# A change to a kernel

A Trainium2 kernel in raw Bass. Each change is traced through the code before it is run; then its result is given, and at the end why.

## The inputs

The reference program's inputs, by name, type and shape:

~~~text
x: float32 [4, 512, 256]
ctx_1024: float32 [4, 512, 256]
fside_BxSxS2_0: float32 [4, 512, 512]
mask_BxSxS2_ik1: int32 [4, 512, 512]
L0_attn_a_param: float32 [256]
L0_attn_w_in: float32 [8, 32, 32]
L0_attn_w_a: float32 [8, 32, 32]
L0_xattn_in_proj_w: float32 [768, 256]
L0_xattn_in_proj_b: float32 [768]
L0_xattn_out_w: float32 [256, 256]
L0_xattn_out_b: float32 [256]
L0_ffn_W_fc: float32 [1024, 256]
L0_ffn_b_fc: float32 [1024]
L0_ffn_A_fc: float32 [16, 256]
L0_ffn_B_fc: float32 [1024, 16]
L0_ffn_W_proj: float32 [256, 1024]
L0_ffn_b_proj: float32 [256]
L0_ffn_A_proj: float32 [16, 1024]
L0_ffn_B_proj: float32 [256, 16]
L1_attn_in_proj_weight: float32 [768, 256]
L1_attn_in_proj_bias: float32 [768]
L1_attn_out_proj_weight: float32 [256, 256]
L1_attn_out_proj_bias: float32 [256]
L1_xattn_wq_k: float32 [256, 256]
L1_xattn_wq_b: float32 [256]
L1_xattn_wk_k: float32 [256, 256]
L1_xattn_wk_b: float32 [256]
L1_xattn_wv_k: float32 [256, 256]
L1_xattn_wv_b: float32 [256]
L1_xattn_wo_k: float32 [256, 256]
L1_xattn_wo_b: float32 [256]
L1_ffn_g1: float32 [256]
L1_ffn_Wq: float32 [256, 256]
L1_ffn_Wdkv: float32 [256, 128]
L1_ffn_Wuk: float32 [128, 256]
L1_ffn_Wuv: float32 [128, 256]
L1_ffn_Wo: float32 [256, 256]
L1_ffn_g2: float32 [256]
L1_ffn_gate_w: float32 [256, 8]
L1_ffn_w1: float32 [8, 256, 512]
L1_ffn_w2: float32 [8, 512, 256]
~~~

## The kernel

This version passes the check below. Parts that the changes do not touch are left out, as marked.

~~~python
import concourse.bass as bass
from concourse import mybir
from contextlib import ExitStack
F32 = mybir.dt.float32
BF16 = mybir.dt.bfloat16
F16 = mybir.dt.float16
I32 = mybir.dt.int32
U32 = mybir.dt.uint32
ALU = mybir.AluOpType
ACT = mybir.ActivationFunctionType
AX = mybir.AxisListType
P = 128
NB, S, D = 4, 512, 256
H, HD = 16, 16
NT = S // P
NC = D // P
G, J = 4, 4
F = 1024
NF = F // P
R = 16
LAT = 128
NE, EH = 8, 512
NH = EH // P
BANK = 512
QSCALE = 0.25
LN_EPS, RMS_EPS = 1e-5, 1e-6
LORA_SCALING = 2.0
QMAX = 127.0
ROUND = 1.5 * 2.0 ** 23
NEG = -998244352.0
LOWEST = -3.0e38
RMAX = bass.bass_isa.ReduceOp.max
Q_PARTS = (0, 0, 1, 1, 0, 2)
K_PARTS = (0, 1, 0, 1, 2, 0)
ROWS = len(Q_PARTS) * HD
Q_SLOPE = ROWS
K_SLOPE = ROWS + 3
LEVEL = ROWS + 6
A_MAX = LEVEL + 6 * (NT - 1)
ALL_ROWS = A_MAX + 3
CLAMP = 8.0
CLAMP_SCALE = 128.0
SLOPES = [2.0 ** (-0.5 * (h + 1)) for h in range(H)]
LEVEL_FROM = {h: 1 if h < 7 else 2 if h < 9 else 3 if h < 10 else NT for h in range(H)}
def clamp_parts(h):
    return 2 if h % 2 == 0 else 1
def clamp_span(h, d):
    bend = CLAMP / SLOPES[h] - d * P
    if d < LEVEL_FROM[h]:
        low = max(r for r in range(-P, P + 1) if r <= bend + 1e-6) + 1
        return ((0, min(P, P - low)), (max(0, low), P)) if low < P else None
    high = min(r for r in range(-P, P + 1) if r >= bend - 1e-6) - 1 if bend > -P else -P
    return ((max(0, -high), P), (0, min(P, P + high))) if high > -P else None
CLAMPED = {}
# ... lines 55 to 62 left out
CLAMP_COLS = _at
PACK = [
# ... lines 65 to 75 left out
PACK_COLS = _at
FFN_AT = PACK_AT["fc"][0]
GATES_END = PACK_AT["l0_qb"][0]
QKV = 3 * NC * D
QKVO = QKV + NC * D
CONST = {"ident": 0, "tri_q": P, "tri_k": 2 * P, "clamp_ident": 3 * P}
CONST_COLS = 4 * P
BATCHES = ((0, 1), (2,), (3,))
FULL = [-(-(2 * S * sum(len(batch) for batch in BATCHES[:k]) - NE * (P - 1)) // P) if k else 0 for k in range(len(BATCHES))]
ALL_TILES = (2 * S * NB - NE) // P + NE
TILES = [upto - done for done, upto in zip(FULL, FULL[1:] + [ALL_TILES])]
REGION = NB * S // P
SPARE = ALL_TILES - 2 * S * NB // P
STORED = NE * REGION + SPARE
FILL = 5
FILLS = STORED // FILL
assert FILLS * FILL == STORED
WEIGHT_SLOTS = 3
KEPT_FROM = 6
SORTS = (1, 2, 2)
PACKED = 8
ROW = D + 2
DUMMY = 2 + ALL_TILES * P
ROUTE, _at = {}, 0
for _name, _n in [("tri", P // 2), ("ones", P // 2), ("numbers", -(-max(TILES) // PACKED) * PACKED), ("powers", PACKED), ("one", NE), ("tile", NE), ("ids", NB * NT), ("unused", ALL_TILES)] + [
# ... lines 101 to 103 left out
ROUTE_COLS = _at
XIN_AT = GATES_END + ROUTE_COLS
assert XIN_AT + 2 * ROW <= PACK_AT["m_lat"][0]
WINDOW, ALIBI, MASKED, CAUSAL = range(4)
UNITS = 4 * NB
QUADS = {WINDOW: 1, ALIBI: NT, MASKED: NT, CAUSAL: NT}
S_BANKS = (0, 1)
T_BANKS = (2, 3, 4)
V_BANK = 5
SIDE_BANKS = (6, 7)
LATE_BANKS = S_BANKS + T_BANKS + (V_BANK,)
PROBS = 3
GROUPED = 2
ROWS_IN, ROWS_OUT = 4, 4
MAXIMA = 4
def kind_of(u):
    return u // NB
def quads(u):
    return QUADS[kind_of(u)]
def seq_of(u):
    return u % NB
def pieces(u):
    return range(0, G, 2)
def piece_of(u, g):
    return max(i for i in pieces(u) if i <= g)
def last_of_piece(u, g):
    return max(i for i in range(G) if piece_of(u, i) == g)
def clamp_column(h, m, d):
    first, end = CLAMPED[h]
    return CLAMP_AT[h] + (m * (end - first) + d - first) * P
def corrections(h, q):
    out = []
    for d in range(*CLAMPED.get(h, (0, 0))):
        if d <= q:
            (lo, hi), _ = clamp_span(h, d)
            out += [((q - d) * P, lo, hi, clamp_column(h, m, d)) for m in range(clamp_parts(h))]
    return out
def key_corrections(h, k):
    runs = []
    for d in range(*CLAMPED.get(h, (0, 0))):
        if k + d < NT:
            _, (lo, hi) = clamp_span(h, d)
            if runs and runs[-1][1] == d * P + lo:
                runs[-1][1] = d * P + hi
            else:
                runs.append([d * P + lo, d * P + hi])
    first = CLAMPED.get(h, (0, 0))[0]
    return [(k * P + lo, k * P + hi, clamp_column(h, m, first) + lo - first * P) for lo, hi in runs for m in range(clamp_parts(h))]
FAMILY = {"RS": "LS", "FS": "LS", "FZ": "RZ"}
FINAL = [[(0, 1, 2, 3)]] * (NB - 1) + [[(0, 1, 2), (3,)]]
NORM_AFTER = {WINDOW: 1, ALIBI: 3, MASKED: 4}
def batch_of(b):
    return [k for k, batch in enumerate(BATCHES) if b in batch][0]
def norm_buffer(n):
    return {0: 3, 2: 0, 5: 0}.get(n, 1)
FIRST_LOADS = {"gates": 1.2, "x0": 2.4, "half": 0.1, "lora": 0.9, "pack": 6.2, "wa": 3.6, "ct": 2.4, "const": 0.6, "x1": 2.4, "k_rows": 0.3,
               "ffn": 9.4, "wo": 1.2, "x2": 2.4, "x3": 2.4}
def streams():
    before, later, ops, score, turned, keys, grouped, values, recips, normal = ([] for _ in range(10))
    context = []
    fills = [("ZF", n) for n in range(FILLS)]
    mask, loads, outs, routes, rows, experts, weights, sums, quant, ffn, kept, added, normed = ([] for _ in range(13))
# ... lines 166 to 224 left out
    tiles = [(k, i) for k, n in enumerate(TILES) for i in range(n)]
    experts += [("EH",) + tiles[0], ("EU",) + tiles[0], ("EH",) + tiles[1]]
    for at in range(1, ALL_TILES):
        up = ("EU",) + tiles[at]
        turn = [("EH",) + tiles[at + 1]] if at + 1 < ALL_TILES else []
        down = [("ED",) + tiles[at - 1]]
        experts += [up] + (turn + down if late(up) else down + turn)
    experts += [("ED",) + tiles[-1]]
    index = [("EI",) + tile for tile in tiles]
    for b in range(NB):
        sums += [("CG", b, v) for v in range(2)]
        added += [("CA", b, t) for t in range(NT)]
        for f in range(len(FINAL[b])):
            normed += [("FS", b, f), ("FZ", b, f), ("SO", b, f)]
    return [first, fills, index, kept, added, normed, ops, turned, values, recips, normal, loads, outs, mask, weights, rows, context, before, later, routes, sums, grouped,
            keys, score, quant, ffn, experts]
SIDE_KINDS = ("LP", "GT", "TR", "LT", "QK", "VP", "OU", "UP", "DN", "HT", "RO", "RB", "EH", "EU", "ED")
FREES_SIDE = {"LP": "ACT", "GT": "ACT", "ZT": "ACT", "TR": "ACT", "LT": "ACT", "UP": "ACT", "HT": "ACT", "EH": "ACT", "ED": "ACT", "RB": "DVE",
              "QK": "DVE", "VP": "DVE", "OU": "DVE", "DN": "DVE", "RO": "DVE", "EU": "DVE"}
def side_items(st):
    if st[0] == "ZT":
        return [st, st]
    return [st] if st[0] in SIDE_KINDS and not (st[0] == "DN" and st[3] > 0) else []
def late(st):
    return st[0] in ("EH", "EU", "ED") and tile_at(*st[1:]) >= KEPT_FROM
def tile_at(k, i):
    return sum(TILES[:k]) + i
def tile_steps(kind, at):
    k = 0
    while at >= TILES[k]:
        at -= TILES[k]
        k += 1
    return (kind, k, at)
def parts_of(st, rings):
    kind, rest = st[0], st[1:]
# ... lines 260 to 268 left out
    def loaded(*names):
        return [(("IN", name), "SP") for name in names]
# ... lines 271 to 280 left out
    if kind in ("WL", "WO"):
# ... lines 282 to 314 left out
        src = {0: (("ZT", b), "ACT"), 1: (("OU", b, 1), "DVE"), 2: (("DN", b, 1, 3), "DVE"), 3: (("OU", NB + b, 1), "DVE"),
               4: (("OU", 2 * NB + b, 1), "DVE")}[n]
# ... lines 317 to 319 left out
        src = (("LZ", b, 4), "ACT") if n == 5 else (("OU", 3 * NB + b, 1), "DVE")
# ... lines 321 to 331 left out
        src = {(0, 1): ("LZ", b, 0), (1, 0): ("LZ", b, 1), (1, 1): ("LZ", b, 2), (2, 1): ("LZ", b, 3), (3, 1): ("RZ", b, 5)}[a, f]
# ... lines 333 to 502 left out
    if kind in ("EW", "EX", "EI", "EH", "EU", "ED"):
        k, i = rest[:2]
        at = tile_at(k, i)
        if kind == "EW":
            room = [(tile_steps(("EU", "ED")[rest[2]], at - WEIGHT_SLOTS), "PE")] if at >= WEIGHT_SLOTS else [(("SX", BATCHES[0][-1], NT - 1), "POOL")]
            return [("SP", 1.1, [(("RB", k), "DVE"), (("V", 3 * NB - 1, G - 1, NT - 1), "PE")] + room, 1.6)]
        if kind == "EI":
            return [("DVE", 0.25, [(("EX", k, i), "SP")])]
        if kind == "EX":
            room = [(tile_steps("EH", at - ROWS_IN), "PE"), (tile_steps("EI", at - ROWS_IN), "DVE")] if at >= ROWS_IN else [(("QK", UNITS - 1, 0, 0), "PE"), (("QK", UNITS - 1, 0, 1), "PE")] if at > 1 else []
            return [("SP", 1.1, [(("SX", BATCHES[k][-1], NT - 1), "POOL")] + room, 0.6)]
        last = [(("S", UNITS - 1, G - 1, NT - 1, J - 1), "DVE"), (("C", UNITS - 1, G - 1), "ACT")] if late(st) else []
        if kind == "EH":
            return [("PE", 0.3, side + last + [(("EX", k, i), "SP")]), ("ACT", 0.4, [(tile_steps("EU", at - 2), "PE")] if at > 1 else [])]
# ... lines 517 to 519 left out
        down = [(("EW", k, i, 1), "SP")] if at < KEPT_FROM else [(("EA", NE - 1), "SP")]
        more = 0.0 if at < KEPT_FROM else 0.8 if at == KEPT_FROM or i % PACKED == 0 else 0.2
        return [("PE", 2 * mm + more, side + last + down + [(("EU", k, i), "DVE")]),
                ("ACT", 0.45, [(tile_steps("ED", at - ROWS_OUT), "POOL")] if at >= ROWS_OUT else [(("QK", UNITS - 1, 1, 0), "PE"), (("QK", UNITS - 1, 1, 1), "PE")] if at > 1 else []), ("POOL", 1.27, [(("EI", k, i), "DVE")], 0.65)]
    if kind == "CG":
        return [("SP", 0.6, [(tile_steps("ED", ALL_TILES - 1 - i), "POOL") for i in range(ROWS_OUT)], 2.6)]
    if kind == "CA":
        b, t = rest
        return [("DVE", 1.0, [(("CG", b, t // 2), "SP")])]
    if kind == "FS":
        b, f = rest
        n = len(FINAL[b][f])
        return [("DVE", 0.2 + 0.5 * n, [(("CA", b, FINAL[b][f][-1]), "DVE")]), ("POOL", 1.04, [])]
    if kind == "FZ":
        b, f = rest
        return [("DVE", 0.35 * len(FINAL[b][f]), [(("FS", b, f), "POOL")])]
    if kind == "SO":
        b, f = rest
        return [("SP", 0.6, [(("FZ", b, f), "DVE")], 0.45 * len(FINAL[b][f]))]
    raise ValueError(kind)
HOP = 0.15
LANDING = 1.9
EXPERTS = ("EW", "EX", "EI", "EH", "EU", "ED", "SX", "CG", "CA")
ATTENTION = ("S", "P", "M", "T", "E", "V", "C", "R", "N", "QK", "SL", "VP", "OP", "OU", "TR", "CL")
LAG = {"IN": 0.3, "CA": 26.5, ("CA", 0): -11.5, ("CA", 1): 8.9, "FS": 8.0, "FZ": 35.3, "SO": 15.8, "OP": -5.3, ("OP", 0): 1.6,
# ... lines 545 to 558 left out
def lag(st):
    if st[0] in ATTENTION:
        return LAG.get(st[0], 0.0) + LAG.get((st[0], kind_of(st[1])), 0.0)
    if st[0] in EXPERTS:
        return LAG.get(st[0], 0.0) + LAG.get((st[0], batch_of(st[1]) if st[0] in ("SX", "CG", "CA") else st[1]), 0.0)
    return LAG.get(st[0], 0.0)
# ... lines 565 to 584 left out
        st = strands[i][heads[i]]
        heads[i] += 1
        at = 0.0
# ... lines 588 to 601 left out
        if st[0] in ("M", "T"):
# ... lines 603 to 608 left out
FILL_MM, FILL_SHARE, FILL_FROM, FILL_UPTO, FILL_WINDOW, FILL_BUSY = 0.056, 0.6, 0.4, 40, 3.4, 0.75
def next_of_rings(order):
    rings, items = {"s": [], "t": [], "side": [], "late": [], "v": []}, []
    for i, st in enumerate(order):
        if st[0] == "S":
            rings["s"].append((i, st))
        elif st[0] in ("M", "T"):
            rings["t"].append((i, st))
        elif st[0] == "V" and st[3] == 0:
            rings["v"].append((i, st))
        elif side_items(st):
            rings["late" if late(st) else "side"] += [(i, item) for item in side_items(st)]
    return rings
def fill(order, ready, pe_runs):
    rings, at = next_of_rings(order), dict.fromkeys(("s", "t", "side", "late", "v"), 0)
# ... lines 624 to 626 left out
    for i, before, begin, end in pe_runs:
# ... lines 628 to 633 left out
        share = sum(max(0.0, min(e, begin) - max(b, begin - FILL_WINDOW)) for b, e in busy[-60:]) / FILL_WINDOW
# ... lines 635 to 656 left out
ORDER = fill(_order, _ready, _runs)
# ... lines 658 to 662 left out
SIDE_ITEMS = [item for st in ORDER if not late(st) for item in side_items(st)]
SIDE_AT = {st: SIDE_ITEMS.index(st) for st in ORDER if side_items(st) and not late(st)}
LATE_ITEMS = [st for st in ORDER if late(st)]
LATE_AT = {st: i for i, st in enumerate(LATE_ITEMS)}
S_ITEMS = [st for st in ORDER if st[0] == "S"]
S_AT = {st: i for i, st in enumerate(S_ITEMS)}
T_ITEMS = [st for st in ORDER if st[0] in ("M", "T")]
T_AT = {st: i for i, st in enumerate(T_ITEMS)}
QUAD_ITEMS = [("V", u, g, s) for u in range(UNITS) for g in range(G) for s in range(quads(u))]
QUAD_AT = {st: i for i, st in enumerate(QUAD_ITEMS)}
NORMS = [st for st in ORDER if st[0] in ("LS", "RS")]
def nth(*st):
    return COUNT[st]
def norm_before(st):
    mine = [x for x in NORMS[:NORMS.index(st)] if norm_buffer(x[2]) == norm_buffer(st[2])]
    return mine[-1] if mine else None
class Tally:
    def __init__(self):
        self.count = 0
    def one(self):
        self.count += 1
        return 1
def decoder(nc, ins, out):
    ctx = ExitStack()
    with ctx:
        def sb(name, shape, dt=F32):
            return ctx.enter_context(nc.sbuf_tensor(name, shape, dt))
        def sem(name):
            return ctx.enter_context(nc.semaphore(name))
# ... lines 692 to 703 left out
        rest = sb("rest", [P, 2, NC, S])
# ... lines 705 to 716 left out
        mp = sb("mp", [P, MAXIMA, NT, 3, J], BF16)
        mrow = [sb(f"mrow{i}", [3 * J, S], BF16) for i in range(2)]
        sq = sb("sq", [P, D], BF16)
        stats = sb("stats", [P, 4, NT, 6])
        mv = sb("mv", [P, 4, NT, 2])
        ve = sb("ve", [P, 4, NT])
        rstd = sb("rstd", [P, 4, NT])
        shift = sb("shift", [P, 4, NT])
        half = sb("half", [P, NT])
        small = sb("small", [P, 24])
        logit = sb("logit", [P, 4, NT * NE])
# ... lines 728 to 731 left out
        share = sb("share", [P, 2, NB, NT])
        of_tile = sb("of_tile", [P, sum(TILES)], U32)
        row_of = sb("row_of", [P, sum(TILES)], U32)
        expert_of = sb("expert_of", [P, sum(TILES)])
        dest = sb("dest", [P, sum(TILES)], U32)
        goal = sb("goal", [P, sum(TILES)])
        held = sb("held", [P, NE])
        taken = sb("taken", [P, NE])
        packed = sb("packed", [P, len(BATCHES), -(-max(TILES) // PACKED)], U32)
        ps = ctx.enter_context(nc.psum_tensor("ps", [P, 8 * BANK], F32))
        def values(u, t, h):
            return va[u % 2][:, t, (HD + 1) * h:(HD + 1) * h + 32]
        def bank(b):
            return ps[:, b * BANK:(b + 1) * BANK]
        def side_bank(*st, i=0):
            if late(st):
                return bank(LATE_BANKS[LATE_AT[st] % len(LATE_BANKS)])
            return bank(SIDE_BANKS[(SIDE_AT[st] + i) % len(SIDE_BANKS)])
        def score_bank(*st):
            return bank(S_BANKS[S_AT[st] % len(S_BANKS)])
        def key_bank(*st):
            return bank(T_BANKS[T_AT[st] % len(T_BANKS)])
        def w(name):
            at, n = PACK_AT[name]
            return pack[:, at:at + n] if at < FFN_AT else room_a[:, at - FFN_AT:at - FFN_AT + n]
        def w3(name, a):
            return w(name).rearrange("p (a n) -> p a n", a=a)
# ... lines 759 to 766 left out
        h2_rows = room_h[:, :].rearrange("p (t n) -> p t n", n=ROW)
        h2 = [h2_rows[:, b * NT:(b + 1) * NT, 0:D] for b in range(NB)]
        ht = y2[:, :, :].rearrange("p t n -> p (t n)").rearrange("p (c s) -> p c s", c=NC)
        def masks(b):
            at = room_a if b % 2 == 0 else room_b
            neg = at[:, 0:1024].bitcast(BF16).rearrange("p (a s) -> p a s", a=NT)
            negt = at[:, 1024:2048].bitcast(BF16).rearrange("p (a s) -> p a s", a=NT)
            return neg, negt, at[:, 2048:4096].rearrange("p (a s) -> p a s", a=NT)
# ... lines 775 to 779 left out
        outr = [room_b[:, 3584 + i * D:3584 + (i + 1) * D] for i in range(2)] + [wa[:, (3 + i) * D:(4 + i) * D] for i in range(2)]
        xin = [pack[:, XIN_AT + i * ROW:XIN_AT + (i + 1) * ROW] for i in range(2)] + [wa[:, i * ROW:(i + 1) * ROW] for i in range(2)]
        kept_rows = prob[:, :, :, :].rearrange("p i j s -> p (i j s)")
        both_rows = [z.rearrange("p (t j n) -> p t j n", t=NT, j=2) for z in [kept_rows[:, b * 2 * NT * D:(b + 1) * 2 * NT * D] for b in range(PROBS)] + [
            rest[:, :, :, :].rearrange("p o c s -> p (o c s)")]]
        rank = ct[:, 1, :].rearrange("p (a n) -> p a n", a=2)
        def route(name):
            at, n = ROUTE[name]
            return pack[:, GATES_END + at:GATES_END + at + n]
        tri, all_ones = route("tri").bitcast(BF16), route("ones").bitcast(BF16)
        xs = nc.dram_tensor("sorted", (STORED * P, ROW), F32, kind="Internal").ap()
        xs_tiles = xs.rearrange("(i p) n -> i p n", p=P)
        ys = nc.dram_tensor("expert_out", (DUMMY + 2 * S * NB, D), F32, kind="Internal").ap()
# ... lines 793 to 797 left out
        def weight(n):
            return wa[:, n * NC * D:(n + 1) * NC * D].rearrange("p (c n) -> p c n", c=NC)
# ... lines 800 to 805 left out
        Q_BIAS = {WINDOW: small[:, 8:10], ALIBI: small[:, 10:12], MASKED: small[:, 16:18]}
        K_BIAS = {WINDOW: w("l0_kb"), ALIBI: w("l1_kb"), MASKED: w("x_kb")}
        V_BIAS = {WINDOW: "l0_vb", ALIBI: "l1_vb", MASKED: "x_vb"}
        O_BIAS = {WINDOW: "l0_ob", ALIBI: "l1_ob", MASKED: "x_ob"}
# ... lines 810 to 835 left out
        s_late = [[sem(f"expert_out_of_{b}_{v}_loaded") for v in range(2)] for b in range(NB)]
# ... lines 837 to 841 left out
        s_v = sem("vector_steps")
        s_g = sem("gpsimd_steps")
# ... lines 844 to 859 left out
        s_var = sem("variance_ready")
        s_rstd = sem("rstd_ready")
        s_norm = sem("normalised")
# ... lines 863 to 912 left out
        s_ei = sem("places_of_tile_ready")
        s_ed = sem("expert_down_product")
        s_edc = sem("expert_down_copied")
        s_ea = sem("expert_added")
        def side_freed(st):
            freed = {"LP": s_lpc, "GT": s_gate, "ZT": s_zc, "TR": s_xt, "LT": s_lat, "UP": s_hid, "HT": s_htc, "QK": s_f,
                     "VP": s_va, "OU": s_res, "DN": s_down, "RO": s_lg, "RB": s_rbc, "EH": s_hx, "EU": s_es, "ED": s_edc}[st[0]]
            return freed, DOWN[st[1:3]] if st[0] == "DN" else COUNT[st]
        DOWN = {st[1:3]: i + 1 for i, st in enumerate(x for x in ORDER if x[0] == "DN" and x[3] == 3)}
        def op_ready(u, g, o):
            mine = piece_of(u, g)
            return s_op[o][mine], 16 * len(Q_PARTS) * sum(mine in pieces(v) for v in range(u + 1))
        block = ctx.enter_context(nc.Block())
        @block.sync
        def _(sp):
            sp.dma_start(pack[:, 0:GATES_END], ins["pack"][:, 0:GATES_END]).then_inc(s_gw, 16)
            sp.dma_start(xg[0], ins["x"][0]).then_inc(s_in[0], 16)
            sp.dma_start(half[:, :], ins["half"]).then_inc(s_const[1], 16)
            sp.dma_start(lora, ins["lora"]).then_inc(s_lora, 16)
            sp.dma_start(pack[:, GATES_END:FFN_AT], ins["pack"][:, GATES_END:FFN_AT]).then_inc(s_pack, 16)
# ... lines 933 to 941 left out
            for st in ORDER:
                kind = st[0]
                if kind == "WL":
                    a = st[1]
                    sp.wait_ge(s_vp, nth("VP", NB * a - 1, 1))
                    sp.wait_ge(s_qk, nth("QK", NB * a - 1, 0, 1))
                    sp.dma_start(wa[:, 0:QKV], ins["attention"][a][:, 0:QKV]).then_inc(s_wa, 16)
                elif kind == "WO":
# ... lines 950 to 1039 left out
                elif kind == "EA":
                    e = st[1]
                    sp.wait_ge(s_t, nth("T", UNITS - 1, G - 1, NT - 1, J - 1))
                    sp.wait_ge(s_s, nth("S", UNITS - 1, G - 1, NT - 1, J - 1))
                    sp.dma_start(of_expert[:, e * NH * D:(e + 1) * NH * D], ins["w2"][e].rearrange("p m n -> p (m n)")).then_inc(s_kept, 16)
                elif kind == "EX":
# ... lines 1046 to 1049 left out
                    if at >= ROWS_IN:
                        sp.wait_ge(s_eh, at - ROWS_IN + 1)
                        sp.wait_ge(s_ei, at - ROWS_IN + 1)
                    elif at > 1:
                        sp.wait_ge(s_qk, nth("QK", UNITS - 1, 0, 0))
                        sp.wait_ge(s_qk, nth("QK", UNITS - 1, 0, 1))
                    sp.wait_ge(s_route, k + 1)
                    r = sp.value_load(row_of[0:1, at:at + 1], min_val=0, max_val=STORED - 1)
                    sp.dma_start(xin[at % ROWS_IN], xs_tiles[bass.ds(r, 1)].rearrange("o p n -> (o p) n")).then_inc(s_ex[at % ROWS_IN], 16)
                elif kind == "CG":
                    b, v = st[1:]
                    for i in range(ROWS_OUT):
                        sp.wait_ge(s_eo[i], 16 * ((ALL_TILES + ROWS_OUT - 1 - i) // ROWS_OUT))
                    if b < PROBS:
                        sp.wait_ge(s_pv, nth("V", UNITS - 1, G - 1, NT - 1))
                    else:
                        sp.wait_ge(s_p1, nth("SL", UNITS - 1, 1))
                        sp.wait_ge(s_p1, nth("SL", UNITS - 1, 0))
                        sp.wait_ge(s_p2, nth("SL", UNITS - 1, 1))
                        sp.wait_ge(s_p2, nth("SL", UNITS - 1, 0))
                    two = slice(2 * v, 2 * v + 2)
                    sp.dma_start(both_rows[b][:, two, :, :].rearrange("p t j n -> p t (j n)"),
                                 ys_tokens[b, :, two, :, :].rearrange("p t j n -> p t (j n)")).then_inc(s_late[b][v], 16)
                elif kind == "SO":
                    b, f = st[1:]
                    ts = slice(FINAL[b][f][0], FINAL[b][f][-1] + 1)
                    sp.wait_ge(s_norm, nth("FZ", b, f))
                    sp.dma_start(out[b][:, ts, :], x[b][:, ts, :]).then_inc(s_out, 16)
            sp.wait_ge(s_out, 16 * sum(len(parts_) for parts_ in FINAL))
        @block.tensor
        def _(pe):
            def sum_of(dst, lhs_rhs):
                for i, (lhs, rhs) in enumerate(lhs_rhs):
                    ins_ = pe.matmul(dst, lhs, rhs, start=(i == 0), stop=(i == len(lhs_rhs) - 1))
                return ins_
            def turn(dst, src, c):
                for t in range(NT):
                    i = pe.transpose(dst[:, t * P:(t + 1) * P], src[:, t, c * P:(c + 1) * P], identf)
                return i
# ... lines 1089 to 1376 left out
        def _(act):
# ... lines 1378 to 1385 left out
            for st in ORDER:
# ... lines 1387 to 1500 left out
                elif kind == "C":
# ... lines 1502 to 1505 left out
                    if before:
                        act.wait_ge(s_spread[i_], 16 * before)
                        act.wait_ge(s_packed[i_], 16 * J * before)
                    act.activation(oraw[i_][:, :], bank(V_BANK), ACT.Copy).then_inc(s_oc, 1)
                elif kind == "HT":
                    b, c = st[1:]
# ... lines 1512 to 1514 left out
                    else:
                        act.wait_ge(s_zf, 16 * FILLS)
                    act.activation(ht[:, c, :], side_bank(*st), ACT.Copy).then_inc(s_htc, 1)
                elif kind == "RA":
                    act.wait_ge(s_dif, COUNT[st])
                    act.activation(logit[:, 2, :], logit[:, 1, :], ACT.Exp).then_inc(s_rexp, 1)
                elif kind == "EH":
# ... lines 1522 to 1525 left out
                    else:
                        act.wait_ge(s_max, nth("S", 3 * NB - 1, G - 1, NT - 1, J - 1))
                        act.wait_ge(s_pv, nth("V", 3 * NB - 1, G - 1, NT - 1))
                    act.activation(hx[at % 2].rearrange("p c s -> p (c s)"), side_bank(*st)[:, 0:D], ACT.Copy).then_inc(s_hx, 1)
                elif kind == "EU":
                    at = tile_at(*st[1:])
                    act.wait_ge(s_eu, at + 1)
                    if at > 1:
                        act.wait_ge(s_ed, at - 1)
                    act.activation(eh[at % 2].rearrange("p m s -> p (m s)"), side_bank(*st), ACT.Tanh, scale=0.5).then_inc(s_th, 1)
                elif kind == "ED":
                    at = tile_at(*st[1:])
                    act.wait_ge(s_ed, at + 1)
                    if at >= ROWS_OUT:
                        act.wait_ge(s_eo[at % ROWS_OUT], 16 * (at // ROWS_OUT))
                    elif at > 1:
                        act.wait_ge(s_qk, nth("QK", UNITS - 1, 1, 0))
                        act.wait_ge(s_qk, nth("QK", UNITS - 1, 1, 1))
                    act.activation(outr[at % ROWS_OUT], side_bank(*st)[:, 0:D], ACT.Copy).then_inc(s_edc, 1)
        @block.gpsimd
        def _(pool):
            for i in range(2):
# ... lines 1548 to 1556 left out
            for st in ORDER:
# ... lines 1558 to 1562 left out
                elif kind == "FS":
                    b, f = st[1:]
                    ts = slice(FINAL[b][f][0], FINAL[b][f][-1] + 1)
                    pool.wait_ge(s_var, COUNT[st])
                    pool.tensor_tensor(rstd[:, 2, ts], ve[:, 2, ts], half[:, ts], ALU.pow).then_inc(s_rstd, 1)
                elif kind in ("LS", "RS"):
                    i_ = norm_buffer(st[2])
                    pool.wait_ge(s_var, COUNT[st])
                    if kind == "RS":
                        pool.tensor_tensor(rstd[:, i_, :], ve[:, i_, :], half[:, :], ALU.pow).then_inc(s_rstd, 1)
                    else:
                        pool.tensor_tensor(rstd[:, i_, :], ve[:, i_, :], half[:, :], ALU.pow).then_inc(s_g, mine.one())
                        pool.wait_ge(s_g, mine.count)
                        pool.tensor_tensor(shift[:, i_, :], mv[:, i_, :, 0], rstd[:, i_, :], ALU.mult).then_inc(s_g, mine.one())
                        pool.wait_ge(s_g, mine.count)
                        pool.tensor_scalar(shift[:, i_, :], shift[:, i_, :], -1.0, None, ALU.mult).then_inc(s_rstd, 1)
                elif kind == "ZF" and st[1] == 0:
                    pool.wait_ge(s_quant, nth("QZ", 1, 1))
                    pool.memset(zeros.rearrange("p a n -> p (a n)"), 0.0).then_inc(s_zero, 1)
                elif kind == "SX":
# ... lines 1583 to 1585 left out
                    pool.wait_ge(s_route, k + 1)
                    pool.wait_ge(s_norm, nth("RZ", b, 6))
                    front = (b - BATCHES[k][0]) * NT + t
                    turn = s_sx[k][front % SORTS[k]]
# ... lines 1590 to 1594 left out
                elif kind == "ED":
                    at = tile_at(*st[1:])
                    pool.wait_ge(s_edc, at + 1)
                    pool.wait_ge(s_ei, at + 1)
                    pool.indirect_dma_start(ys[:, :], bass.IndirectOffsetOnAxis(dest[:, at:at + 1], 0), outr[at % ROWS_OUT], None).then_inc(s_eo[at % ROWS_OUT], 16)
                elif kind == "XB":
                    u, f = st[1:]
# ... lines 1602 to 1608 left out
        def _(dve):
# ... lines 1610 to 1632 left out
            for st in ORDER:
# ... lines 1634 to 1860 left out
                        dve.tensor_tensor(r1, r1, w("before"), ALU.mult).then_inc(s_v, mine.one())
# ... lines 1862 to 1877 left out
                elif kind == "RB":
# ... lines 1879 to 1912 left out
                    dve.tensor_tensor_scan(ends, route("one"), free, 0.0, ALU.mult, ALU.add).then_inc(s_v, mine.one())
                    dve.wait_ge(s_v, mine.count)
                    dve.tensor_tensor(first, ends, free, ALU.subtract).then_inc(s_v, mine.one())
                    dve.tensor_tensor(off[:, 0:NE], route("tile"), taken[:, :], ALU.add).then_inc(s_v, mine.one())
                    dve.tensor_scalar(off[:, NE:NE + 1], ends[:, NE - 1:NE], -1.0, float(NE * REGION), ALU.mult, ALU.add).then_inc(s_v, mine.one())
                    dve.wait_ge(s_v, mine.count)
                    dve.tensor_tensor(off[:, 0:NE], off[:, 0:NE], first, ALU.subtract).then_inc(s_v, mine.one())
                    dve.tensor_scalar(more, first, -1.0, float(TILES[k]), ALU.mult, ALU.add).then_inc(s_v, mine.one())
                    dve.wait_ge(s_v, mine.count)
                    dve.tensor_tensor(step, off[:, 1:NE + 1], off[:, 0:NE], ALU.subtract).then_inc(s_v, mine.one())
                    dve.tensor_tensor(more, more, free, ALU.min).then_inc(s_v, mine.one())
                    dve.wait_ge(s_v, mine.count)
# ... lines 1925 to 1930 left out
                    dve.wait_ge(s_v, mine.count)
                    dve.tensor_tensor(low, both, top, ALU.subtract).then_inc(s_v, mine.one())
                    dve.wait_ge(s_v, mine.count)
                    for j, which in enumerate((top, low)):
                        dve.tensor_scalar(place[:, j, b0:bs[-1] + 1, :].rearrange("p b t -> p (b t)"), which, -1.0, None, ALU.add).then_inc(s_v, mine.one())
                        dve.tensor_tensor(eq.rearrange(te, e=NE), by_place.rearrange(te, e=NE),
                                          which.rearrange("p (t a) -> p t a", a=1).to_broadcast([P, nt, NE]), ALU.is_equal).then_inc(s_v, mine.one())
                        dve.wait_ge(s_v, mine.count)
                        if j == 0:
                            dve.tensor_tensor(run.rearrange(te, e=NE), eq.rearrange(te, e=NE),
                                              route("tile").rearrange("p (a e) -> p a e", a=1).to_broadcast([P, nt, NE]), ALU.mult).then_inc(s_v, mine.one())
                            dve.wait_ge(s_v, mine.count)
                            dve.tensor_reduce(h2_rows[:, NT * b0:NT * b0 + nt, D + 1], run.rearrange(te, e=NE), AX.X, ALU.add).then_inc(s_v, mine.one())
                            dve.tensor_copy(h2_rows[:, NT * b0:NT * b0 + nt, D], route("ids")[:, NT * b0:NT * b0 + nt]).then_inc(s_v, mine.one())
                        dve.tensor_tensor(eq, eq, cb, ALU.mult).then_inc(s_v, mine.one())
                        dve.wait_ge(s_v, mine.count)
                        dve.tensor_reduce(share[:, j, b0:bs[-1] + 1, :].rearrange("p b t -> p (b t)"), eq.rearrange(te, e=NE), AX.X, ALU.add
                                          ).then_inc(s_v, mine.one())
                        dve.wait_ge(s_v, mine.count)
                    nk, ng = TILES[k], -(-TILES[k] // PACKED)
                    wide = rank[:, 0, 0:ng * PACKED * NE]
                    dve.tensor_tensor(wide.rearrange("p (i e) -> p i e", e=NE),
                                      route("numbers")[:, 0:ng * PACKED].rearrange("p (i a) -> p i a", a=1).to_broadcast([P, ng * PACKED, NE]),
# ... lines 1954 to 1958 left out
                    dve.tensor_scalar(of_tile[:, tile_at(k, 0):tile_at(k, nk)], tile_of[:, 0:nk], NE - 1.0, None, ALU.min).then_inc(s_v, mine.one())
                    dve.tensor_scalar(expert_of[:, tile_at(k, 0):tile_at(k, nk)], tile_of[:, 0:nk], NE - 1.0, float(REGION), ALU.min, ALU.mult).then_inc(s_v, mine.one())
                    dve.tensor_tensor(wide.rearrange("p (i e) -> p i e", e=NE), wide.rearrange("p (i e) -> p i e", e=NE),
                                      step.rearrange("p (a e) -> p a e", a=1).to_broadcast([P, ng * PACKED, NE]), ALU.mult).then_inc(s_v, mine.one())
# ... lines 1963 to 1979 left out
                elif kind == "EI":
                    at = tile_at(*st[1:])
                    rows_ = xin[at % ROWS_IN]
                    dve.wait_ge(s_ex[at % ROWS_IN], 16 * (at // ROWS_IN + 1))
                    dve.scalar_tensor_tensor(goal[:, at:at + 1], rows_[:, D + 1:D + 2], expert_of[:, at:at + 1], rows_[:, D:D + 1], ALU.not_equal, ALU.add
                                             ).then_inc(s_v, mine.one())
                    dve.wait_ge(s_v, mine.count)
                    dve.tensor_tensor(dest[:, at:at + 1], goal[:, at:at + 1], route("unused")[:, at:at + 1], ALU.max).then_inc(s_ei, 1)
                elif kind == "CA":
                    b, t = st[1:]
                    for j in range(2):
                        at = NT * b + t
                        src = both_rows[b][:, t, j, :]
                        dve.wait_ge(s_late[b][t // 2], 16)
                        if j:
                            dve.wait_ge(s_ea, 2 * at + 1)
                        dve.scalar_tensor_tensor(x[b][:, t, :], src, share[:, j, b, t:t + 1], x[b][:, t, :], ALU.mult, ALU.add).then_inc(s_ea, 1)
                elif kind == "FS":
                    b, f = st[1:]
                    tiles = FINAL[b][f]
                    ts = slice(tiles[0], tiles[-1] + 1)
                    dve.wait_ge(s_ea, 2 * nth("CA", b, tiles[-1]))
                    for t in tiles:
                        dve.bn_stats(stats[:, 2, t, :], x[b][:, t, :]).then_inc(s_v, mine.one())
                    dve.wait_ge(s_v, mine.count)
                    for t in tiles:
                        dve.bn_aggr(mv[:, 2, t, :], stats[:, 2, t, :]).then_inc(s_v, mine.one())
                    dve.wait_ge(s_v, mine.count)
                    dve.tensor_scalar(ve[:, 2, ts], mv[:, 2, ts, 1], LN_EPS, None, ALU.add).then_inc(s_var, 1)
                elif kind == "FZ":
                    b, f = st[1:]
                    dve.wait_ge(s_rstd, nth("FS", b, f))
                    for t in FINAL[b][f]:
                        i = dve.tensor_scalar(x[b][:, t, :], x[b][:, t, :], mv[:, 2, t, 0:1], rstd[:, 2, t:t + 1], ALU.subtract, ALU.mult)
                    i.then_inc(s_norm, 1)
def nth_of(st, kind):
    return [x for x in ORDER if x[0] == kind].index(st) + 1
def by_heads(np, v, a):
    a = v.reshape(v.shape[:-1] + (len(pieces(NB * a)), -1, HD))
    return np.ascontiguousarray(np.swapaxes(a, -1, -2)).reshape(v.shape)
def lay_out(np, i):
    def rows(m):
        return np.ascontiguousarray(m.reshape(m.shape[0] // P, P, -1).transpose(1, 0, 2)).reshape(P, -1)
    def column(v):
        return np.ascontiguousarray(v.reshape(-1, P).T)
    def everywhere(v):
        return np.broadcast_to(v.reshape(1, -1), (P, v.size))
    def diagonal(m):
        out = np.zeros((NC, P, P), np.float32)
        for h in range(8):
            c, at = h // 4, 32 * (h % 4)
            out[c, at:at + 32, at:at + 32] = m[h]
        return np.ascontiguousarray(out.transpose(1, 0, 2)).reshape(P, NC * P)
    w0, b0 = i["L0_xattn_in_proj_w"], i["L0_xattn_in_proj_b"]
# ... lines 2034 to 2055 left out
    half = np.zeros((P, D), np.float32)
# ... lines 2057 to 2060 left out
    def tiles(a):
        return np.ascontiguousarray(a.reshape(NB, a.shape[1] // P, P, a.shape[2]).transpose(0, 2, 1, 3))
# ... lines 2063 to 2073 left out
    def in_parts(v, count=3, dtype=bf16):
        out = []
        for _ in range(count):
            out.append(v.astype(dtype))
            v = (v - out[-1].astype(np.float32)).astype(np.float32)
        return out
# ... lines 2080 to 2082 left out
    one = np.ones((3, H, S), bf16)
# ... lines 2084 to 2088 left out
        mine = np.broadcast_to((tile == s).astype(np.float32), (H, S))
# ... lines 2090 to 2095 left out
        bias = (rel * slope[h]).astype(np.float32)
# ... lines 2097 to 2110 left out
        nt = NT * n
# ... lines 2112 to 2114 left out
def kernel(**inputs):
# ... lines 2116 to 2120 left out
    ins = {name: nc.dram_tensor(f"in_{name}", a.shape, mybir.dt.from_np(a.dtype), kind="ExternalInput").ap()
           for name, a in arrays.items()}
    out = nc.dram_tensor("out", (NB, P, NT, D), F32, kind="ExternalOutput").ap()
# ... lines 2124 to 2128 left out
~~~

## The check

Each version is built for the chip and then run in the instruction-level simulator with its race detector on. The run must end, and the outputs must be finite and agree with the reference within bounds. A version can fail by a data race, a semaphore race, a deadlock, NaN or inf, wrong values, a read of memory that it has not written, or a refusal by the build. The simulator fills memory that was never written with NaN and refuses most reads of bytes that still belong to an earlier tile.

## Change 1, to the kernel above

~~~diff
--- before.py
+++ after.py
@@ -94,7 +94,7 @@
 KEPT_FROM = 6
 SORTS = (1, 2, 2)
 PACKED = 8
-ROW = D + 2
+ROW = D + 4
 DUMMY = 2 + ALL_TILES * P
 ROUTE, _at = {}, 0
 for _name, _n in [("tri", P // 2), ("ones", P // 2), ("numbers", -(-max(TILES) // PACKED) * PACKED), ("powers", PACKED), ("one", NE), ("tile", NE), ("ids", NB * NT), ("unused", ALL_TILES)] + [
@@ -149,8 +149,8 @@
                 runs.append([d * P + lo, d * P + hi])
     first = CLAMPED.get(h, (0, 0))[0]
     return [(k * P + lo, k * P + hi, clamp_column(h, m, first) + lo - first * P) for lo, hi in runs for m in range(clamp_parts(h))]
-FAMILY = {"RS": "LS", "FS": "LS", "FZ": "RZ"}
-FINAL = [[(0, 1, 2, 3)]] * (NB - 1) + [[(0, 1, 2), (3,)]]
+FAMILY = {"RS": "LS", "FS": "LS"}
+FINAL = [[(0, 1, 2, 3)]] * (NB - 1) + [[(0, 1), (2, 3)]]
 NORM_AFTER = {WINDOW: 1, ALIBI: 3, MASKED: 4}
 def batch_of(b):
     return [k for k, batch in enumerate(BATCHES) if b in batch][0]
@@ -233,7 +233,7 @@
     index = [("EI",) + tile for tile in tiles]
     for b in range(NB):
         sums += [("CG", b, v) for v in range(2)]
-        added += [("CA", b, t) for t in range(NT)]
+        added += [("CA", b, v) for v in range(2)]
         for f in range(len(FINAL[b])):
             normed += [("FS", b, f), ("FZ", b, f), ("SO", b, f)]
     return [first, fills, index, kept, added, normed, ops, turned, values, recips, normal, loads, outs, mask, weights, rows, context, before, later, routes, sums, grouped,
@@ -507,7 +507,7 @@
             room = [(tile_steps(("EU", "ED")[rest[2]], at - WEIGHT_SLOTS), "PE")] if at >= WEIGHT_SLOTS else [(("SX", BATCHES[0][-1], NT - 1), "POOL")]
             return [("SP", 1.1, [(("RB", k), "DVE"), (("V", 3 * NB - 1, G - 1, NT - 1), "PE")] + room, 1.6)]
         if kind == "EI":
-            return [("DVE", 0.25, [(("EX", k, i), "SP")])]
+            return [("DVE", 0.35, [(("EX", k, i), "SP")])]
         if kind == "EX":
             room = [(tile_steps("EH", at - ROWS_IN), "PE"), (tile_steps("EI", at - ROWS_IN), "DVE")] if at >= ROWS_IN else [(("QK", UNITS - 1, 0, 0), "PE"), (("QK", UNITS - 1, 0, 1), "PE")] if at > 1 else []
             return [("SP", 1.1, [(("SX", BATCHES[k][-1], NT - 1), "POOL")] + room, 0.6)]
@@ -520,22 +520,21 @@
         down = [(("EW", k, i, 1), "SP")] if at < KEPT_FROM else [(("EA", NE - 1), "SP")]
         more = 0.0 if at < KEPT_FROM else 0.8 if at == KEPT_FROM or i % PACKED == 0 else 0.2
         return [("PE", 2 * mm + more, side + last + down + [(("EU", k, i), "DVE")]),
-                ("ACT", 0.45, [(tile_steps("ED", at - ROWS_OUT), "POOL")] if at >= ROWS_OUT else [(("QK", UNITS - 1, 1, 0), "PE"), (("QK", UNITS - 1, 1, 1), "PE")] if at > 1 else []), ("POOL", 1.27, [(("EI", k, i), "DVE")], 0.65)]
+                ("ACT", 0.45, [(("EI", k, i), "DVE")] + ([(tile_steps("ED", at - ROWS_OUT), "POOL")] if at >= ROWS_OUT else [(("QK", UNITS - 1, 1, 0), "PE"), (("QK", UNITS - 1, 1, 1), "PE")] if at > 1 else [])), ("POOL", 1.27, [], 0.65)]
     if kind == "CG":
         return [("SP", 0.6, [(tile_steps("ED", ALL_TILES - 1 - i), "POOL") for i in range(ROWS_OUT)], 2.6)]
     if kind == "CA":
-        b, t = rest
-        return [("DVE", 1.0, [(("CG", b, t // 2), "SP")])]
+        return [("DVE", 1.15, [(("CG",) + rest, "SP")])]
     if kind == "FS":
         b, f = rest
         n = len(FINAL[b][f])
-        return [("DVE", 0.2 + 0.5 * n, [(("CA", b, FINAL[b][f][-1]), "DVE")]), ("POOL", 1.04, [])]
+        return [("DVE", 0.2 + 0.48 * n, [(("CA", b, FINAL[b][f][-1] // 2), "DVE")]), ("POOL", 1.7, [])]
     if kind == "FZ":
         b, f = rest
-        return [("DVE", 0.35 * len(FINAL[b][f]), [(("FS", b, f), "POOL")])]
+        return [("ACT", 0.4 * len(FINAL[b][f]), [(("FS", b, f), "POOL")])]
     if kind == "SO":
         b, f = rest
-        return [("SP", 0.6, [(("FZ", b, f), "DVE")], 0.45 * len(FINAL[b][f]))]
+        return [("SP", 0.6, [(("FZ", b, f), "ACT")], 0.45 * len(FINAL[b][f]))]
     raise ValueError(kind)
 HOP = 0.15
 LANDING = 1.9
@@ -717,11 +716,11 @@
         mp = sb("mp", [P, MAXIMA, NT, 3, J], BF16)
         mrow = [sb(f"mrow{i}", [3 * J, S], BF16) for i in range(2)]
         sq = sb("sq", [P, D], BF16)
-        stats = sb("stats", [P, 4, NT, 6])
-        mv = sb("mv", [P, 4, NT, 2])
-        ve = sb("ve", [P, 4, NT])
-        rstd = sb("rstd", [P, 4, NT])
-        shift = sb("shift", [P, 4, NT])
+        stats = sb("stats", [P, 4 + NB, NT, 6])
+        mv = sb("mv", [P, 4 + NB, NT, 2])
+        ve = sb("ve", [P, 4 + NB, NT])
+        rstd = sb("rstd", [P, 4 + NB, NT])
+        shift = sb("shift", [P, 4 + NB, NT])
         half = sb("half", [P, NT])
         small = sb("small", [P, 24])
         logit = sb("logit", [P, 4, NT * NE])
@@ -734,7 +733,9 @@
         row_of = sb("row_of", [P, sum(TILES)], U32)
         expert_of = sb("expert_of", [P, sum(TILES)])
         dest = sb("dest", [P, sum(TILES)], U32)
+        is_low = sb("is_low", [P, sum(TILES)])
         goal = sb("goal", [P, sum(TILES)])
+        gate = sb("gate", [P, sum(TILES)])
         held = sb("held", [P, NE])
         taken = sb("taken", [P, NE])
         packed = sb("packed", [P, len(BATCHES), -(-max(TILES) // PACKED)], U32)
@@ -914,6 +915,7 @@
         s_ed = sem("expert_down_product")
         s_edc = sem("expert_down_copied")
         s_ea = sem("expert_added")
+        s_fin = sem("final_norm_applied")
         def side_freed(st):
             freed = {"LP": s_lpc, "GT": s_gate, "ZT": s_zc, "TR": s_xt, "LT": s_lat, "UP": s_hid, "HT": s_htc, "QK": s_f,
                      "VP": s_va, "OU": s_res, "DN": s_down, "RO": s_lg, "RB": s_rbc, "EH": s_hx, "EU": s_es, "ED": s_edc}[st[0]]
@@ -1073,7 +1075,7 @@
                 elif kind == "SO":
                     b, f = st[1:]
                     ts = slice(FINAL[b][f][0], FINAL[b][f][-1] + 1)
-                    sp.wait_ge(s_norm, nth("FZ", b, f))
+                    sp.wait_ge(s_fin, nth("FZ", b, f))
                     sp.dma_start(out[b][:, ts, :], x[b][:, ts, :]).then_inc(s_out, 16)
             sp.wait_ge(s_out, 16 * sum(len(parts_) for parts_ in FINAL))
         @block.tensor
@@ -1541,7 +1543,14 @@
                     elif at > 1:
                         act.wait_ge(s_qk, nth("QK", UNITS - 1, 1, 0))
                         act.wait_ge(s_qk, nth("QK", UNITS - 1, 1, 1))
-                    act.activation(outr[at % ROWS_OUT], side_bank(*st)[:, 0:D], ACT.Copy).then_inc(s_edc, 1)
+                    act.wait_ge(s_ei, at + 1)
+                    act.activation(outr[at % ROWS_OUT], side_bank(*st)[:, 0:D], ACT.Copy, scale=gate[:, at:at + 1]).then_inc(s_edc, 1)
+                elif kind == "FZ":
+                    b, f = st[1:]
+                    act.wait_ge(s_rstd, nth("FS", b, f))
+                    for t in FINAL[b][f]:
+                        i = act.activation(x[b][:, t, :], x[b][:, t, :], ACT.Identity, bias=shift[:, 4 + b, t:t + 1], scale=rstd[:, 4 + b, t:t + 1])
+                    i.then_inc(s_fin, 1)
         @block.gpsimd
         def _(pool):
             for i in range(2):
@@ -1564,7 +1573,11 @@
                     b, f = st[1:]
                     ts = slice(FINAL[b][f][0], FINAL[b][f][-1] + 1)
                     pool.wait_ge(s_var, COUNT[st])
-                    pool.tensor_tensor(rstd[:, 2, ts], ve[:, 2, ts], half[:, ts], ALU.pow).then_inc(s_rstd, 1)
+                    pool.tensor_tensor(rstd[:, 4 + b, ts], ve[:, 4 + b, ts], half[:, ts], ALU.pow).then_inc(s_g, mine.one())
+                    pool.wait_ge(s_g, mine.count)
+                    pool.tensor_tensor(shift[:, 4 + b, ts], mv[:, 4 + b, ts, 0], rstd[:, 4 + b, ts], ALU.mult).then_inc(s_g, mine.one())
+                    pool.wait_ge(s_g, mine.count)
+                    pool.tensor_scalar(shift[:, 4 + b, ts], shift[:, 4 + b, ts], -1.0, None, ALU.mult).then_inc(s_rstd, 1)
                 elif kind in ("LS", "RS"):
                     i_ = norm_buffer(st[2])
                     pool.wait_ge(s_var, COUNT[st])
@@ -1947,6 +1960,10 @@
                         dve.tensor_reduce(share[:, j, b0:bs[-1] + 1, :].rearrange("p b t -> p (b t)"), eq.rearrange(te, e=NE), AX.X, ALU.add
                                           ).then_inc(s_v, mine.one())
                         dve.wait_ge(s_v, mine.count)
+                    mine_rows = h2_rows[:, NT * b0:NT * b0 + nt, :]
+                    both_shares = [share[:, j, b0:bs[-1] + 1, :].rearrange("p b t -> p (b t)") for j in range(2)]
+                    dve.tensor_copy(mine_rows[:, :, D + 2], both_shares[0]).then_inc(s_v, mine.one())
+                    dve.tensor_tensor(mine_rows[:, :, D + 3], both_shares[1], both_shares[0], ALU.subtract).then_inc(s_v, mine.one())
                     nk, ng = TILES[k], -(-TILES[k] // PACKED)
                     wide = rank[:, 0, 0:ng * PACKED * NE]
                     dve.tensor_tensor(wide.rearrange("p (i e) -> p i e", e=NE),
@@ -1981,37 +1998,33 @@
                     at = tile_at(*st[1:])
                     rows_ = xin[at % ROWS_IN]
                     dve.wait_ge(s_ex[at % ROWS_IN], 16 * (at // ROWS_IN + 1))
-                    dve.scalar_tensor_tensor(goal[:, at:at + 1], rows_[:, D + 1:D + 2], expert_of[:, at:at + 1], rows_[:, D:D + 1], ALU.not_equal, ALU.add
+                    dve.tensor_scalar(is_low[:, at:at + 1], rows_[:, D + 1:D + 2], expert_of[:, at:at + 1], None, ALU.not_equal).then_inc(s_v, mine.one())
+                    dve.wait_ge(s_v, mine.count)
+                    dve.tensor_tensor(goal[:, at:at + 1], is_low[:, at:at + 1], rows_[:, D:D + 1], ALU.add).then_inc(s_v, mine.one())
+                    dve.scalar_tensor_tensor(gate[:, at:at + 1], is_low[:, at:at + 1], rows_[:, D + 3:D + 4], rows_[:, D + 2:D + 3], ALU.mult, ALU.add
                                              ).then_inc(s_v, mine.one())
                     dve.wait_ge(s_v, mine.count)
                     dve.tensor_tensor(dest[:, at:at + 1], goal[:, at:at + 1], route("unused")[:, at:at + 1], ALU.max).then_inc(s_ei, 1)
                 elif kind == "CA":
-                    b, t = st[1:]
+                    b, v = st[1:]
+                    two = slice(2 * v, 2 * v + 2)
+                    dve.wait_ge(s_late[b][v], 16)
                     for j in range(2):
-                        at = NT * b + t
-                        src = both_rows[b][:, t, j, :]
-                        dve.wait_ge(s_late[b][t // 2], 16)
                         if j:
-                            dve.wait_ge(s_ea, 2 * at + 1)
-                        dve.scalar_tensor_tensor(x[b][:, t, :], src, share[:, j, b, t:t + 1], x[b][:, t, :], ALU.mult, ALU.add).then_inc(s_ea, 1)
+                            dve.wait_ge(s_ea, 2 * nth("CA", b, v) - 1)
+                        dve.tensor_tensor(x[b][:, two, :], both_rows[b][:, two, j, :], x[b][:, two, :], ALU.add).then_inc(s_ea, 1)
                 elif kind == "FS":
                     b, f = st[1:]
                     tiles = FINAL[b][f]
                     ts = slice(tiles[0], tiles[-1] + 1)
-                    dve.wait_ge(s_ea, 2 * nth("CA", b, tiles[-1]))
+                    dve.wait_ge(s_ea, 2 * nth("CA", b, tiles[-1] // 2))
                     for t in tiles:
-                        dve.bn_stats(stats[:, 2, t, :], x[b][:, t, :]).then_inc(s_v, mine.one())
+                        dve.bn_stats(stats[:, 4 + b, t, :], x[b][:, t, :]).then_inc(s_v, mine.one())
                     dve.wait_ge(s_v, mine.count)
                     for t in tiles:
-                        dve.bn_aggr(mv[:, 2, t, :], stats[:, 2, t, :]).then_inc(s_v, mine.one())
-                    dve.wait_ge(s_v, mine.count)
-                    dve.tensor_scalar(ve[:, 2, ts], mv[:, 2, ts, 1], LN_EPS, None, ALU.add).then_inc(s_var, 1)
-                elif kind == "FZ":
-                    b, f = st[1:]
-                    dve.wait_ge(s_rstd, nth("FS", b, f))
-                    for t in FINAL[b][f]:
-                        i = dve.tensor_scalar(x[b][:, t, :], x[b][:, t, :], mv[:, 2, t, 0:1], rstd[:, 2, t:t + 1], ALU.subtract, ALU.mult)
-                    i.then_inc(s_norm, 1)
+                        dve.bn_aggr(mv[:, 4 + b, t, :], stats[:, 4 + b, t, :]).then_inc(s_v, mine.one())
+                    dve.wait_ge(s_v, mine.count)
+                    dve.tensor_scalar(ve[:, 4 + b, ts], mv[:, 4 + b, ts, 1], LN_EPS, None, ALU.add).then_inc(s_var, 1)
 def nth_of(st, kind):
     return [x for x in ORDER if x[0] == kind].index(st) + 1
 def by_heads(np, v, a):
~~~

### Trace

1. The hunks in order.
 - `ROW` goes from 258 to 260. It sets the widths of `xs`, `h2_rows` and `xin`.
 - `FAMILY` drops `"FZ": "RZ"`. `FINAL` for sequence 3 becomes (0,1),(2,3).
 - `CA` is indexed (b, v), two per sequence.
 - `parts_of` changes: `ED` on ACT needs `EI`, and `FZ` moves to ACT.
 - `stats`, `mv`, `ve`, `rstd`, `shift` get `4 + NB` slots. `is_low`, `gate` and semaphore `s_fin` are new.
 - `SO` waits on `s_fin`. ACT `ED` waits on `s_ei` and scales by `gate`. ACT gains `FZ`.
 - Pool `FS` makes `rstd` and `shift` in slot 4+b.
 - `RB` writes row columns D+2 and D+3. `EI` splits and makes `gate`. `CA` becomes plain adds, `FS` uses slot 4+b, and DVE loses `FZ`.

2. Does the wider row collide in `wa`? `xin[2]` is now columns 0:260 and `xin[3]` is 260:520. `outr[2]` begins at 3*256 = 768, so they stay apart. The weights there are in blocks of NC*D = 512, so `xin[3]` crossed into the second block before (516) and now reaches 520. The added columns 516:520 lie among the first columns of the same block and chunk as 512:516. For tiles 2 and 3, `EX` waits `nth("QK", UNITS - 1, 0, 0)` and `(…, 0, 1)`. The consumer of 512:516 also consumes 516:520, since both sit inside one 128-column slice, so the same waits cover it.

3. Does it collide in `pack`? `xin[1]` ends at XIN_AT+520. The line `assert XIN_AT + 2 * ROW <= PACK_AT["m_lat"][0]` guards the end. The PACK table is left out, so the slack of four columns cannot be computed; the existing guard would make it a build error.

4. `h2_rows` rearranges all of `room_h` by n=ROW and needs 16*260 = 4160 columns. The declaration of `room_h`, the `zeros` view and the `SX` DMA line are left out. Nothing printed shows a literal 258, and `xs` itself follows `ROW`. Memory growth is small: 128 B for the rows, 704 B for the norm buffers, 2*39*4 = 312 B for the new tiles.

5. Who writes D+2 and D+3 before `SX` ships the row? `share[:, j]` is reduced in the loop and each trip ends with `dve.wait_ge(s_v, mine.count)`, so both shares have landed. Then `tensor_copy` writes D+2 and `tensor_tensor` subtract writes D+3, each [P, nt] against [P, nt]: batch 0 has nt = 8, the others 4. Both increment `s_v`. Could `SX` read them early? It waits `s_route, k + 1`, raised at the end of `RB` in left-out lines, after further dependent chain steps whose `s_v` waits take `mine.count` and so include these two. The order comes from those waits, not from issue.

6. `EI` for at = 0: wait `s_ex[0]` at 16. `is_low` is written and `s_v` waited. `goal` = is_low + id, and `gate` = is_low*(low-top)+top. `s_v` is waited again, then `dest` raises `s_ei`. For at = 20 the slot is 0 and the count is 16*6. For at = 38 the slot is 2, wait 16*10. Pointer scalars are fp32 [P,1] in SBUF, which VectorE may take. `gate` column `at` is complete before `s_ei` reaches at+1. Reuse of `xin` waits `s_ei, at - ROWS_IN + 1`, which follows the last read of D+2 and D+3.

7. What does a fill row give? With zeros in the row, is_low is 0 or 1, D+3 and D+2 are 0, so `gate` = 0 and the output is finite. `dest` still takes the `unused` number by max. A real row gets top for its first expert and low for the other, matching the old `share` factors; the product is linear, so moving it before the scatter keeps the value up to rounding.

8. ACT `ED`: `act.wait_ge(s_ei, at + 1)` precedes the read of `gate[:, at:at + 1]`. `activation` takes a [P,1] scale operand by the Trainium skill's ScalarE page, and PSUM input with an fp32 SBUF output is legal. Can the new wait make a cycle? `EI` at needs `EX` at, which needs `EH` and `EI` of at-4; none needs `ED` at. `parts_of` lists `("EI", k, i)` for the ACT part, so the order generator places `EI` first. No cycle appears.

9. `CA`: `two` selects tiles 2v and 2v+1, shape [P,2,256] on all three operands. `s_late[b][v]` at 16 matches one `CG` DMA filling both tiles. `s_ea`: CA(0,0) adds 1 and 2, and its j=1 waits 2*1-1 = 1. CA(1,1) is number 4 and waits 7. CA(3,1) is number 8 and waits 15. The j=1 read of `x` therefore follows the j=0 write. `FS` (3,0) waits 2*7 = 14 and `FS` (3,1) waits 16. The tiles read are exactly those covered.

10. `FS`: `bn_stats`, wait, `bn_aggr`, wait, then `ve` raises `s_var`. Pool waits `s_var, COUNT[st]`, so both `ve` and `mv` are ready. `rstd` is waited through `s_g` before `shift`, again before the negation, and only the last op raises `s_rstd`, once per `FS`. That keeps the `LS` family count. Slots 4..7 are separate per b, and the two parts of b=3 use disjoint `ts`, so no earlier reader is overwritten.

11. ACT `FZ`: it waits `s_rstd, nth("FS", b, f)`, which implies `shift` and `rstd` landed and, through `s_var`, that every `bn_stats` read of `x` finished. The result is x*rstd - mean*rstd, the same layer norm. `Identity` with bias and scale pointers is the engine's free affine, and in-place at equal addresses. Only the last activation increments `s_fin`; does it cover the earlier tiles? The Trainium skill's PSUM page calls the ScalarE queue strict FIFO and attached updates fire on completion, so the last one's completion follows the others'.

12. Counts of `FZ`: with the family entry gone it counts itself 1..5, and `s_fin` gets five increments; `SO` waits that number. `s_norm` loses the `FZ` increments, and the `RZ` family loses the same entries, so waits such as `nth("RZ", b, 6)` stay aligned. The final `s_out` target is 16*5 = 80, with five `SO` DMAs.

13. Forecast. No printed step leads to a failure. The open points are unseen lines sized by `ROW` and the pack slack. The riskiest new access is ACT's read of `gate`, closed by `act.wait_ge(s_ei, at + 1)` behind DVE's `s_v` wait. The version is expected to pass.

Verdict before the run: it passes the check (chance of passing: 82 in 100).

### Result

The version passed the check.

## Why change 1 passed

A near version failed with a data race:

~~~text
RaceCondition: Single-core race (core 0)
WRITE(mv) without proper synchronization with prior op READ(mv) which is Pool instruction #175, but this WRITE is only synchronized with Pool instructions through #130.
Prior Instruction I-22478 :  PL TensorTensor wait:S[gpsimd_steps]>=41 out=[dt.float32@shift_set+8:[[16, 128], [1, 4]]] in=[dt.float32@mv_set+16:[[32, 128], [2, 4]], dt.float32@rstd_set+8:[[16, 128], [1, 4]]] op=AluOpType.mult  update:S[gpsimd_steps]++1
Current Instruction I-27605 : DVE BNStatsAggregate wait:S[vector_steps]>=773 out=[dt.float32@mv_set+16:[[32, 128], [1, 2]]] in=[dt.float32@stats_set+48:[[96, 128], [1, 6]]]  update:S[vector_steps]++1
~~~

From that version to this one:

~~~diff
--- before.py
+++ after.py
@@ -717,9 +717,9 @@
         mrow = [sb(f"mrow{i}", [3 * J, S], BF16) for i in range(2)]
         sq = sb("sq", [P, D], BF16)
-        stats = sb("stats", [P, 4, NT, 6])
-        mv = sb("mv", [P, 4, NT, 2])
-        ve = sb("ve", [P, 4, NT])
-        rstd = sb("rstd", [P, 4, NT])
-        shift = sb("shift", [P, 4, NT])
+        stats = sb("stats", [P, 4 + NB, NT, 6])
+        mv = sb("mv", [P, 4 + NB, NT, 2])
+        ve = sb("ve", [P, 4 + NB, NT])
+        rstd = sb("rstd", [P, 4 + NB, NT])
+        shift = sb("shift", [P, 4 + NB, NT])
         half = sb("half", [P, NT])
         small = sb("small", [P, 24])
@@ -1550,5 +1550,5 @@
                     act.wait_ge(s_rstd, nth("FS", b, f))
                     for t in FINAL[b][f]:
-                        i = act.activation(x[b][:, t, :], x[b][:, t, :], ACT.Identity, bias=shift[:, 2, t:t + 1], scale=rstd[:, 2, t:t + 1])
+                        i = act.activation(x[b][:, t, :], x[b][:, t, :], ACT.Identity, bias=shift[:, 4 + b, t:t + 1], scale=rstd[:, 4 + b, t:t + 1])
                     i.then_inc(s_fin, 1)
         @block.gpsimd
@@ -1574,9 +1574,9 @@
                     ts = slice(FINAL[b][f][0], FINAL[b][f][-1] + 1)
                     pool.wait_ge(s_var, COUNT[st])
-                    pool.tensor_tensor(rstd[:, 2, ts], ve[:, 2, ts], half[:, ts], ALU.pow).then_inc(s_g, mine.one())
+                    pool.tensor_tensor(rstd[:, 4 + b, ts], ve[:, 4 + b, ts], half[:, ts], ALU.pow).then_inc(s_g, mine.one())
                     pool.wait_ge(s_g, mine.count)
-                    pool.tensor_tensor(shift[:, 2, ts], mv[:, 2, ts, 0], rstd[:, 2, ts], ALU.mult).then_inc(s_g, mine.one())
+                    pool.tensor_tensor(shift[:, 4 + b, ts], mv[:, 4 + b, ts, 0], rstd[:, 4 + b, ts], ALU.mult).then_inc(s_g, mine.one())
                     pool.wait_ge(s_g, mine.count)
-                    pool.tensor_scalar(shift[:, 2, ts], shift[:, 2, ts], -1.0, None, ALU.mult).then_inc(s_rstd, 1)
+                    pool.tensor_scalar(shift[:, 4 + b, ts], shift[:, 4 + b, ts], -1.0, None, ALU.mult).then_inc(s_rstd, 1)
                 elif kind in ("LS", "RS"):
                     i_ = norm_buffer(st[2])
@@ -2020,10 +2020,10 @@
                     dve.wait_ge(s_ea, 2 * nth("CA", b, tiles[-1] // 2))
                     for t in tiles:
-                        dve.bn_stats(stats[:, 2, t, :], x[b][:, t, :]).then_inc(s_v, mine.one())
+                        dve.bn_stats(stats[:, 4 + b, t, :], x[b][:, t, :]).then_inc(s_v, mine.one())
                     dve.wait_ge(s_v, mine.count)
                     for t in tiles:
-                        dve.bn_aggr(mv[:, 2, t, :], stats[:, 2, t, :]).then_inc(s_v, mine.one())
-                    dve.wait_ge(s_v, mine.count)
-                    dve.tensor_scalar(ve[:, 2, ts], mv[:, 2, ts, 1], LN_EPS, None, ALU.add).then_inc(s_var, 1)
+                        dve.bn_aggr(mv[:, 4 + b, t, :], stats[:, 4 + b, t, :]).then_inc(s_v, mine.one())
+                    dve.wait_ge(s_v, mine.count)
+                    dve.tensor_scalar(ve[:, 4 + b, ts], mv[:, 4 + b, ts, 1], LN_EPS, None, ALU.add).then_inc(s_var, 1)
 def nth_of(st, kind):
     return [x for x in ORDER if x[0] == kind].index(st) + 1
~~~

The place most easily broken is the final norm's statistics. In the kernel before the change, Pool's `FS` read no `mv`. `FZ` ran on DVE and waited on `s_rstd`, and the `normed` strand puts it before the next `FS`. That wait also held back DVE's next statistics.

The change makes Pool read `mv[:, 4 + b, ts, 0]` for `shift` and moves `FZ` to ACT, so DVE loses that wait. What keeps it right is the slot `4 + b` in arrays of `4 + NB`: each sequence has its own, and the two parts of sequence 3 use disjoint `ts`.

The near version kept slot 2 for every sequence. Its message names the pair: Pool's I-22478 reads `mv_set+16` over four tiles, and DVE's I-27605, a `BNStatsAggregate`, writes `mv_set+16`. A row of 32 elements with 8 per slot puts +16 at slot 2, tile 0. `norm_buffer` returns only 0, 1 and 3, so both are `FS` steps. The write waits only on `vector_steps`, and DVE is synchronised with Pool only through #130, short of #175.

The rule comes from the message: a write must be ordered after another engine's earlier read. Separate slots would also keep ACT's reads of `shift` and `rstd` clear of Pool's next writes; that pair was not run.

On a chip. No chip run of this version is shown, and a pass in the simulator leaves that open.

The trace in hindsight. The forecast was right. Step 10 decided it: "Slots 4..7 are separate per b" is what the near version lacks, though the step never names the DVE wait lost with `FZ`.

Recounted: 704 B and 312 B of growth, 39 tiles, `EI` waits of 16*6 and 16*10, `CA` waits 1, 7 and 15, `FS` waits 14 and 16, `s_out` 80.

The consumer claim in step 2, `room_h` and pack slack in steps 3 and 4, and the `s_route` chain in step 5 rested on left-out lines. The pass settles these for the simulator. In step 11, completion in order is drawn from the strict FIFO queue.

To carry over. When a step moves from one engine to another, list the waits that the old engine loses, and check whether its next write to a reused statistics slot can overtake another engine's new read of that slot.
